# A change to a kernel

A Trainium2 kernel in raw Bass. Each change is traced through the code before it is run; then its result is given, and at the end why.

## The inputs

From the reference program:

~~~python
kernel_name = 'mk_recurrent_d2_jaxref_r8_4f5700'
~~~

The reference program's inputs, by name, type and shape:

~~~text
L0_attn_x: float32 [16, 256, 128]
L0_attn_Wq: float32 [128, 512]
L0_attn_Wk: float32 [128, 512]
L0_attn_Wv: float32 [128, 128]
L0_attn_Wg: float32 [128, 128]
L0_attn_Wgk1: float32 [128, 16]
L0_attn_Wgk2: float32 [16, 512]
L0_attn_bgk2: float32 [512]
L0_attn_Wo: float32 [128, 128]
L0_attn_gnw: float32 [32]
L0_ffn_Wg: float32 [8, 128]
L0_ffn_W1: float32 [8, 512, 128]
L0_ffn_b1: float32 [8, 512]
L0_ffn_Wo: float32 [128, 256]
L0_ffn_bo: float32 [128]
L1_attn_w_qkv: float32 [128, 384]
L1_attn_w_proj: float32 [128, 128]
L1_ffn_router_w: float32 [16, 128]
L1_ffn_router_bias: float32 [16]
L1_ffn_bank_mag: float32 [16, 128, 256]
L1_ffn_bank_freq: float32 [16, 128, 256]
L1_ffn_bank_phase: float32 [16, 256]
L1_ffn_bank_down: float32 [16, 256, 128]
L1_ffn_norm_w: float32 [128]
~~~

## The kernel

This version passes the check below. Parts that the changes do not touch are left out, as marked.

~~~python
import concourse.bass as bass
from concourse import mybir
from contextlib import ExitStack
F32 = mybir.dt.float32
BF16 = mybir.dt.bfloat16
I32 = mybir.dt.int32
ACT = mybir.ActivationFunctionType
ALU = mybir.AluOpType
AX = mybir.AxisListType.X
BLOCKED = "blocked"
NT = 32
NB = 16
NG = 8
E0, E1 = 8, 16
G0, G1 = 18, 20
TWO_PI = 6.2831845
INV2PI = 0.15915494309189535
MAGIC = 12582912.0
SETS = {"exp_and_others": (ACT.Exp, ACT.Tanh), "natural_log_exp_and_others": (ACT.Exp, ACT.Ln), "silu_and_others": (ACT.Tanh, ACT.Sin)}
TABLED = (ACT.Exp, ACT.Tanh, ACT.Ln, ACT.Sin)
class Tok:
    def __init__(self, sem=None, val=None, at=0.0):
        self.sem, self.val, self.at, self.used, self.queued = sem, val, at, False, False
class Op:
    def __init__(self, e, ws, f, tok, inc, us, more, func, stream, n):
        self.e, self.ws, self.f, self.tok, self.inc, self.us, self.more = e, ws, f, tok, inc, us, more
        self.func, self.stream, self.n, self.below = func, stream, n, 0.0
class Queues:
    ENG = ("pe", "act", "dve", "pool", "sp")
    def __init__(self, nc, ctx):
        self.sem = {e: ctx.enter_context(nc.semaphore(f"done_{e}")) for e in self.ENG}
        self.ops = []
        self.q = {e: [] for e in self.ENG}
        self.rings = {}
        self.clock = {e: 0.0 for e in self.ENG}
        self.latest, self.stream = 0.0, -1
        self.nc, self.ctx = nc, ctx
    def _flat(self, waits):
        ws = []
        for w in waits:
            ws += w if isinstance(w, (list, tuple)) else [w]
        return ws
    def _add(self, e, ws, f, tok, inc, us, more, func=None):
        begin = max([self.clock[e]] + [w.at + 0.15 for w in ws])
        self.clock[e] = begin + us
        tok.at = begin + us + more
        self.latest = max(self.latest, tok.at)
        self.ops.append(Op(e, ws, f, tok, inc, us, more, func, self.stream, len(self.ops)))
        return tok
    def op(self, e, f, *waits, us=0.2, func=None):
        return self._add(e, self._flat(waits), f, Tok(self.sem[e]), 1, us, 0.1 if e == "pe" else 0.0, func)
    def dma(self, e, f, ring, n, *waits, us=0.6, more=2.0):
        r = self.rings.setdefault(ring, [[], 0])
        if len(r[0]) < n:
            r[0].append([self.ctx.enter_context(self.nc.semaphore(f"dma_{ring}{len(r[0])}")), None])
        slot = r[0][r[1] % n]
        r[1] += 1
        ws = self._flat(([slot[1]] if slot[1] else [],) + waits)
        t = Tok(slot[0], (slot[1].val if slot[1] else 0) + 16)
        slot[1] = t
        return self._add(e, ws, f, t, 16, us, more)
    def order(self):
        of = {id(o.tok): o for o in self.ops}
        before, last = {}, {}
        for o in self.ops:
            before[o.n] = last.get((o.e, o.stream))
            last[o.e, o.stream] = o
        for o in reversed(self.ops):
            o.below += o.us + o.more
            for w in o.ws:
                p = of[id(w)]
                p.below = max(p.below, o.below + 0.15)
            p = before[o.n]
            if p:
                p.below = max(p.below, o.below - p.more)
        left = {e: [o for o in self.ops if o.e == e] for e in self.ENG}
        clock = {e: 0.0 for e in self.ENG}
        table = None
        best = {e: None for e in self.ENG}
        stale = set(self.ENG)
        waiting = {}
        for o in self.ops:
            for w in o.ws:
                waiting.setdefault(id(w), set()).add(o.e)
        look = 200
        slack = 0.3
        while True:
            for e in stale:
                seen, found = set(), None
                for i, o in enumerate(left[e][:look]):
                    if o.stream in seen:
                        continue
                    seen.add(o.stream)
                    if not all(w.queued for w in o.ws):
                        continue
                    at = max([clock[e]] + [w.at + 0.15 for w in o.ws])
                    load = 1.28 if o.func in TABLED and table not in SETS_OF[o.func] else 0.0
                    k = (max(at + load - clock[e] - slack, 0.0), -o.below)
                    if found is None or k < found[0]:
                        found = (k, i, o, at, load)
                best[e] = found
            c = [(f[3], e) for e, f in best.items() if f]
            if not c:
                break
            e = min(c)[1]
            _, i, o, at, load = best[e]
            del left[e][i]
            clock[e] = at + load + o.us
            if load:
                table = SETS_OF[o.func][0]
            o.tok.at = clock[e] + o.more
            o.tok.queued = True
            self.q[e].append(o)
            stale = {e} | waiting.get(id(o.tok), set())
        assert not any(left.values())
        self.end = max(clock.values())
        for e in ("act", "dve", "pool"):
            own = [o for o in self.q[e] if o.inc == 1]
            for a, b in zip(own, own[2:]):
                b.ws = b.ws + [a.tok]
        for o in self.ops:
            for w in o.ws:
                w.used = True
            if o.inc == 16:
                o.tok.used = True
    def count(self):
        for e in self.ENG:
            n = 0
            for o in self.q[e]:
                if o.inc == 1 and o.tok.used:
                    n += 1
                    o.tok.val = n
    def tables(self):
        funcs = [(i, o.func) for i, o in enumerate(self.q["act"]) if o.func in TABLED]
        loads, have = {}, None
        for k, (i, f) in enumerate(funcs):
            if have and f in SETS[have]:
                continue
            def serves(name):
                return next((m for m in range(k, len(funcs)) if funcs[m][1] not in SETS[name]), len(funcs))
            have = loads[i] = max(SETS_OF[f], key=serves)
        return loads
    def write(self, e, eng):
        seen = {}
        loads = self.tables() if e == "act" else {}
        for i, o in enumerate(self.q[e]):
# ... lines 147 to 157 left out
            if o.tok.used:
                ins.then_inc(o.tok.sem, o.inc)
SETS_OF = {f: [n for n, fs in SETS.items() if f in fs] for f in TABLED}
class Bank:
    def __init__(self, t):
        self.t, self.held, self._free = t, False, []
    @property
    def free(self):
        return self._free
    @free.setter
    def free(self, toks):
        self._free, self.held = toks, False
class Buf:
    def __init__(self, ap, free=()):
        self.ap, self.free = ap, list(free)
def build(nc, A, out):
    ctx = ExitStack()
    with ctx:
        Q = Queues(nc, ctx)
        op, dma = Q.op, Q.dma
        words = 53200
        arena = ctx.enter_context(nc.sbuf_tensor("arena", [128, words], F32))
        at = [0]
        def sb(n, dt=F32):
            w = n if dt in (F32, I32) else (n + 1) // 2
            o = at[0]
            at[0] += w
            assert at[0] <= words, at[0]
            v = arena[:, o:o + w]
            return v if dt == F32 else v.bitcast(dt)
        banks = [Bank(ctx.enter_context(nc.psum_tensor(f"bank{i}", [128, 512], F32))) for i in range(8)]
        def take(r=None):
            b = min((b for b in banks if not b.held), key=lambda b: max([w.at for w in b.free], default=0.0))
            b.held = True
            return b
        pe_rate = 1200
        def mm(o, l, r, *w, start=True, stop=True):
            us = max(64, r.free_size()) / pe_rate * (4 if r.dtype == F32 else 1)
            return op("pe", lambda e: e.matmul(o, l, r, start=start, stop=stop, skip_group_check=True), *w, us=us)
        def tr(o, i, ident, *w):
            return op("pe", lambda e: e.transpose(o, i, ident), *w, us=0.055)
        def act(o, i, f, *w, scale=1.0, bias=0.0):
            us = 0.08 + i.free_size() * 0.00083
            if not isinstance(bias, float):
                us += 0.09
            if f == ACT.Copy:
                return op("act", lambda e: e.activation(o, i, f, scale=scale), *w, us=us)
            return op("act", lambda e: e.activation(o, i, f, scale=scale, bias=bias), *w, us=us, func=f)
        def cost(eng, a):
            return 0.07 + a.free_size() * (0.00104 if eng == "dve" else 0.002)
        def tt(o, a, b, f, *w, eng="dve"):
            return op(eng, lambda e: e.tensor_tensor(o, a, b, f), *w, us=cost(eng, o))
        def ts(o, a, s1, s2, f1, f2, *w, eng="dve"):
            if s2 is None:
                return op(eng, lambda e: e.tensor_scalar(o, a, s1, None, f1), *w, us=cost(eng, o))
            return op(eng, lambda e: e.tensor_scalar(o, a, s1, s2, f1, f2), *w, us=cost(eng, o))
        def stt(o, a, s, b, f1, f2, *w):
            return op("dve", lambda e: e.scalar_tensor_tensor(o, a, s, b, f1, f2), *w, us=cost("dve", o))
        def cp(o, i, *w, eng="dve"):
            return op(eng, lambda e: e.tensor_copy(o, i), *w, us=cost(eng, o))
        def red(o, i, f, *w, negate=None):
            if negate:
                return op("dve", lambda e: e.tensor_reduce(o, i, AX, f, negate=True), *w, us=cost("dve", i))
            return op("dve", lambda e: e.tensor_reduce(o, i, AX, f), *w, us=cost("dve", i))
        def power(o, i, n, *w):
            return op("pool", lambda e: e.tensor_tensor(o, i, half[:, 0:n], ALU.pow), *w, t_half, us=0.3 + 0.17 * n)
        def recip(o, i, *w):
            return op("dve", lambda e: e.reciprocal(o, i), *w, us=0.1 + 0.007 * i.free_size())
        def fill(o, v, *w):
            return op("pool", lambda e: e.memset(o, v), *w, us=cost("pool", o))
        def bc(ap, axis, shape):
            return ap.unsqueeze(axis).to_broadcast(shape)
        def load(o, i, *w, us=0.6, more=2.5):
            return dma("sp", lambda e: e.dma_start(o, i), "ld", 24, *w, us=us, more=more)
        x = sb(4096).rearrange("p (t d) -> p t d", t=NT)
        xn = sb(4096).rearrange("p (t d) -> p t d", t=NT)
        xnT = sb(4096)
        s_all = sb(4096).rearrange("p (t d) -> p t d", t=NT)
        o_all = s_all
        cst = sb(128 * 6 + 24 + 64 + 80 + 1)
        ident, tri, ones = cst[:, 0:128], cst[:, 128:256], cst[:, 256:384]
# ... lines 239 to 284 left out
        oT = Buf(sb(512))
        gscr = Buf(sb(512))
        X1 = at[0]
        at[0] = X0
        MF = sb(16384, BF16).rearrange("p (z c) -> p z c", z=2)
        stage1 = [Buf(sb(1024)) for _ in range(2)]
        rsc1 = Buf(arena[:, at[0]:at[0] + 6144])
        DN = sb(4096)
# ... lines 293 to 299 left out
        at[0] = X1
# ... lines 301 to 309 left out
        at[0] = X1
        bufQs = Buf(sb(1024, BF16).rearrange("p (u c) -> p u c", u=2))
        bufKs = Buf(sb(1024, BF16).rearrange("p (u c) -> p u c", u=2))
# ... lines 313 to 315 left out
        PT = [Buf(sb(3072)) for _ in range(2)]
        ry = Buf(sb(32))
        yt = Buf(sb(256))
        yT = Buf(sb(256))
        at[0] = max(Y1, at[0])
        xTb = [Buf(sb(1024, BF16).rearrange("p (z c) -> p z c", z=2)) for _ in range(2)]
        xs = [nc.dram_tensor(f"xs{l}", (G * 512, 128), F32).ap() for l, G in enumerate((G0, G1))]
        ys = [nc.dram_tensor(f"ys{l}", (G * 512, 128), F32).ap() for l, G in enumerate((G0, G1))]
# ... lines 324 to 335 left out
        t_one = [fill(g1T[b].ap[0:32, :], 1.0) for b in range(2)]
# ... lines 337 to 342 left out
        t_ngTb = cp(negTb, negmT_c, t_cst)
        def split(dst, src, st, tok0, n=1024):
            done = []
            for c in range(src.shape[1] // n):
# ... lines 347 to 357 left out
        def weights0():
            tw1.extend((yield from split(W1, A["W1"], stage0, [], 512)))
        zt = [[], []]
        def zeros():
            while len(tw1) < 8:
                yield BLOCKED
            for l, G in enumerate((G0, G1)):
                v = xs[l].rearrange("(p r) d -> p (r d)", p=128)
                n = G * 512
                for o in range(0, n, 1024):
                    m = min(1024, n - o)
                    zt[l].append(dma("sp", lambda e, v=v, o=o, m=m: e.dma_start(v[:, o:o + m], zero[:, 0:m]), "zf", 20, t_zero))
                    yield
# ... lines 371 to 374 left out
        def norm(l, g, ready, free):
# ... lines 376 to 388 left out
            t = power(rs, va, 4, t)
            t = tt(xo, xo, bc(rs, 2, [128, 4, 128]), ALU.mult, t)
            t_n[l][g] = t
            yield
            b = take("B2")
            for k in range(4):
                t2 = tr(b.t[:, 128 * k:128 * k + 128], xn[:, 4 * g + k, :], ident, t, t_cst, b.free)
            t2 = act(xnT[:, 512 * g:512 * g + 512], b.t[:, :], ACT.Copy, t2, free)
            b.free = [t2]
            t_xT[l][g] = t2
            yield
        res, scat, ydone, tab = {}, {}, {}, {}
        def route(l, E, rs_):
            R = rs_.ap
            free = rs_.free
            o = [0]
            def s(n, dt=F32):
                w = n if dt == F32 else (n + 1) // 2
                v = R[:, o[0]:o[0] + w]
                o[0] += w
                return v if dt == F32 else v.bitcast(dt)
            n = NT * E
            L3 = s(n).rearrange("p (t e) -> p t e", e=E)
# ... lines 412 to 425 left out
            O = s(2 * n, BF16)
            Oem = O.rearrange("p (e k t) -> p e k t", e=E, k=2)
            tO = []
            for k in range(2):
# ... lines 430 to 432 left out
                t = red(ix, cand, ALU.max, t)
                t = tt(cand, bc(rev[E], 1, sh), bc(ix, 2, sh), ALU.is_equal, t)
                t2 = cp(Oem[:, :, k, :].rearrange("p e t -> p t e"), cand, t)
                tO.append(t2)
                yield
                if k == 0:
                    if l == 0:
                        cexp = s(n).rearrange("p (t e) -> p t e", e=E)
                        td = tt(cexp, L3, bc(m[0], 2, sh), ALU.subtract, t2)
                        t_e = act(cexp, cexp, ACT.Exp, td)
                    t = stt(L3, cand, -1e30, L3, ALU.mult, ALU.add, t2)
            N = 64 * E
            nh = N // 2
            cu, to, inc = s(N), s(N), s(N)
            for lhs, tl, dst in ((trib, t_trib, cu), (onesb, t_onb, to)):
                for i in range(2):
                    c = take("B2")
                    t = mm(c.t[:, 0:nh], lhs, O[:, nh * i:nh * i + nh], tO, tl, c.free)
                    t = act(dst[:, nh * i:nh * i + nh], c.t[:, 0:nh], ACT.Copy, t)
                    c.free = [t]
            t_to = t
            onesc = s(N)
            t = fill(onesc, 1.0, free)
            yield
            t = op("dve", lambda e: e.tensor_tensor_scan(inc, onesc, to, 0.0, ALU.mult, ALU.add), t, t_to, us=2.2)
            t_ex = tt(inc, inc, to, ALU.subtract, t)
            to3 = to.rearrange("p (e b) -> p e b", e=E)
            ne, nt_, en = s(E), s(E), s(E)
            t = red(ne, to3, ALU.add, t_ex)
            sh2 = [128, E, 64]
            t = tt(to3, bc(ne, 2, sh2), bc(thr, 1, sh2), ALU.is_gt, t)
            t = red(nt_, to3, ALU.add, t)
            t = op("dve", lambda e: e.tensor_tensor_scan(en, onesc[:, 0:E], nt_, 0.0, ALU.mult, ALU.add), t)
            t_en = t
            t = tt(nt_, en, nt_, ALU.subtract, t)
# ... lines 468 to 523 left out
        def scatter(l):
            while len(zt[l]) < (G0, G1)[l] // 2:
                yield BLOCKED
            toks = []
            for t_ in range(NT):
                for k in range(2):
                    toks.append(dma("pool", lambda e, t_=t_, k=k: e.indirect_dma_start(
                        xs[l][:, :], bass.IndirectOffsetOnAxis(ap=slot_i[l][:, 32 * k + t_:32 * k + t_ + 1], axis=0),
                        xn[:, t_, :], None), "sc", 16, res[l], t_n[l][t_ // 4], zt[l], us=1.05, more=2.5))
                if t_ % 4 == 3:
                    yield
            scat[l] = toks
        s_tok = [[None] * NG, [None] * NG]
        n1, n2 = [0], [0]
        part_of = {}
        def gla1():
            for b in range(NB):
                i2 = b % 2
                while t_xT[0][b // 2] is None or n2[0] < b - 1:
                    yield BLOCKED
                cols = slice(256 * b, 256 * b + 256)
                tx = t_xT[0][b // 2]
                k = take("A1")
                t = mm(k.t[0:16, 0:256], Wgk1, xnT[:, cols], tx, t_gk1, k.free)
                G = g1T[i2]
                t_g1 = act(G.ap[0:16, :], k.t[0:16, 0:256], ACT.Copy, t, t_one, G.free)
                k.free = [t_g1]
                yield
                e, r = bufE, bufR
                for hp in range(2):
                    k = take("A1")
                    for h in range(2):
                        hh = 2 * hp + h
                        t = mm(k.t[:, 256 * h:256 * h + 256], Wgk2[0:17, 128 * hh:128 * hh + 128], G.ap[0:17, :], t_g1, t_gk2, k.free)
                    hs = slice(512 * hp, 512 * hp + 512)
                    t_a = act(e.ap[:, hs], k.t[:, :], ACT.Abs, t, e.free)
# ... lines 560 to 569 left out
                P, N = bufP[i2], bufN
# ... lines 571 to 584 left out
                for hp in range(2):
                    hs = slice(512 * hp, 512 * hp + 512)
                    k = take("A1")
                    for h in range(2):
                        hh = 2 * hp + h
                        t = mm(k.t[:, 256 * h:256 * h + 256], Wk[:, 128 * hh:128 * hh + 128], xnT[:, cols], t_wk, k.free)
                    t_k = tt(ki.ap[:, hs], k.t[:, :], N.ap[:, hs], ALU.mult, t, t_N, ki.free)
                    k.free = [t_k]
                    yield t
                N.free = [t_k]
                v = bufV[i2]
                k = take("A1")
                for u in range(2):
                    t = mm(k.t[:, 256 * u:256 * u + 256], xnT[:, 256 * b + 128 * u:256 * b + 128 * u + 128], Wvg, t_wvg, k.free)
                kv = k.t[:, :].rearrange("p (u z c) -> p u z c", u=2, z=2)
                v3 = v.ap.rearrange("p (u c) -> p u c", u=2)
                t_v = act(v3, kv[:, :, 0, :], ACT.Copy, t, v.free)
                gr = gring[b // 2 % 2]
                gv = gr.ap.rearrange("p (w u c) -> p w u c", w=2, u=2)[:, b % 2]
                t_g = act(gv, kv[:, :, 1, :], ACT.Copy, t, gr.free if b % 2 == 0 else [])
                k.free = [t_g]
                part_of[b] = (t_q, t_k, t_v, t_g)
                n1[0] = b + 1
                yield t
        def gla2():
            for b in range(NB):
                while n1[0] <= b or len(zt[1]) < G1 // 2:
                    yield BLOCKED
                i2 = b % 2
                t_q, t_k, t_v, t_g = part_of[b]
                P, qg, ki, v, AT, kT = bufP[i2], bufQ[i2], bufK[i2], bufV[i2], bufAT, bufKT
                q4 = qg.ap.rearrange("p (h c) -> p h c", h=4)
                k4 = ki.ap.rearrange("p (h c) -> p h c", h=4)
                for u in range(2):
                    us = slice(128 * u, 128 * u + 128)
                    k = take("A2")
                    for h in range(4):
                        t_tr = tr(k.t[:, 128 * h:128 * h + 128], k4[:, h, us], ident, t_k, t_cst, k.free)
                    t_kT = act(kT.ap[:, 512 * u:512 * u + 512], k.t[:, :], ACT.Copy, t_tr, kT.free)
                    k.free = [t_kT]
                    yield t_tr
                for u in range(2):
                    us = slice(128 * u, 128 * u + 128)
                    k = take("A2")
                    for h in range(4):
                        t = mm(k.t[:, 128 * h:128 * h + 128], k4[:, h, us], q4[:, h, us], t_q, t_k, k.free)
                    t_A = tt(AT.ap[:, 512 * u:512 * u + 512].rearrange("p (h c) -> p h c", h=4),
                             k.t[:, :].rearrange("p (h c) -> p h c", h=4), bc(maskA, 1, [128, 4, 128]), ALU.mult, t, AT.free, t_cst)
                    k.free = [t_A]
                    yield t
# ... lines 635 to 643 left out
                S = bufS
# ... lines 645 to 662 left out
                for u in range(2):
                    for h in range(4):
                        oc = slice(128 * u + 32 * h, 128 * u + 32 * h + 32)
                        t = mm(k.t[:, oc], AT.ap[:, 512 * u + 128 * h:512 * u + 128 * h + 128], v.ap[:, 128 * u + 32 * h:128 * u + 32 * h + 32],
                               t_A, t_v, k.free, stop=False)
                        for c in range(2):
                            n = 2 * u + c
                            if n:
                                t = mm(k.t[64 * c:64 * c + 64, oc], q4[:, h, 64 * n:64 * n + 64], S.ap[:, 128 * (n - 1) + 32 * h:128 * (n - 1) + 32 * h + 32],
                                       t_S[n - 1], start=False, stop=True)
                AT.free, v.free, S.free, qg.free = [t], [t], [t], [t]
                t_o = act(o_all[:, 2 * b:2 * b + 2, :], k.t[:, 0:256].rearrange("p (u c) -> p u c", u=2), ACT.Copy, t, *zt)
                k.free = [t_o]
                n2[0] = b + 1
                yield
                if b % 2 == 0:
                    continue
                g = b // 2
                of = o_all[:, 4 * g:4 * g + 4, :].rearrange("p t d -> p (t d)")
                o8 = of.rearrange("p (a c) -> p a c", c=32)
                gr = gring[g % 2]
                s3 = gscr.ap
                ms = ostats[:, 16 * g:16 * g + 16]
                t = act(s3, of, ACT.Square, t_o, gscr.free)
                t = red(ms, s3.rearrange("p (a c) -> p a c", c=32), ALU.add, t)
                t = ts(ms, ms, 1.0 / 32, 1e-5, ALU.mult, ALU.add, t)
                t = power(ms, ms, 16, t)
                te = act(s3, gr.ap, ACT.Tanh, t, t_g, scale=0.5)
                yield
                t = tt(o8, o8, bc(ms, 2, [128, 16, 32]), ALU.mult, t)
                te = stt(s3, s3, 1.0, gr.ap, ALU.add, ALU.mult, te)
                t = tt(of, of, s3, ALU.mult, te, t)
                gscr.free = [t]
                gr.free = [te]
                yield
                k = take("A2")
                for c in range(4):
                    t2 = tr(k.t[:, 128 * c:128 * c + 128], o_all[:, 4 * g + c, :], ident, t, k.free)
                t3 = act(oT.ap, k.t[:, :], ACT.Copy, t2, oT.free)
                k.free = [t3]
                yield
                k = take("A2")
                for c in range(4):
                    t2 = mm(k.t[:, 128 * c:128 * c + 128], oT.ap[:, 128 * c:128 * c + 128], Wo, t3, t_wos, k.free)
                oT.free = [t2]
                t4 = act(of, k.t[:, :], ACT.Copy, t2)
                k.free = [t4]
                s_tok[0][g] = t4
                yield
        up_done = [0, 0]
        h_tok = {}
        def rows(l, g, xsb):
            b = xsb[g % 2]
            src = xs[l][512 * g:512 * g + 512, :].rearrange("(j p) d -> p j d", p=128)
            return dma("sp", lambda e: e.dma_start(b.ap.rearrange("p (j d) -> p j d", j=4), src), "xs", 2, scat[l], b.free)
        def turn(l, g, xsb, ld):
            k = take("B2")
            for j in range(4):
                t = tr(k.t[:, 128 * j:128 * j + 128], xsb[g % 2].ap[:, 128 * j:128 * j + 128], ident, ld, k.free)
            xsb[g % 2].free = [t]
            b = xTb[g % 2]
            t = act(b.ap[:, 0, :], k.t[:, :], ACT.Copy, t, b.free)
            t = tt(b.ap[:, 1, :], k.t[:, :], b.ap[:, 0, :], ALU.subtract, t)
            k.free = [t]
            return t
        def up(l, E, W, g, j, k, *w):
            b = xTb[g % 2]
            c4 = slice(128 * j, 128 * j + 128)
            def f(e):
                v = e.value_load(ei[l][0:1, 4 * g + j:4 * g + j + 1], min_val=0, max_val=E - 1)
                for c in range(4):
                    hi = W[:, 0, bass.DynSlice(v * 512 + 128 * c, 128)]
                    lo = W[:, 1, bass.DynSlice(v * 512 + 128 * c, 128)]
                    o = k.t[:, 128 * c:128 * c + 128]
                    e.matmul(o, hi, b.ap[:, 0, c4], start=True, stop=False, skip_group_check=True)
                    e.matmul(o, hi, b.ap[:, 1, c4], start=False, stop=False, skip_group_check=True)
                    r = e.matmul(o, lo, b.ap[:, 0, c4], start=False, stop=True, skip_group_check=True)
                return r
            return op("pe", f, *w, us=0.9)
        def store(l, g, k, yb, t):
            y = yb[g % 2]
            t = cp(y.ap, k.t[:, :], t, y.free)
            k.free = [t]
            dst = ys[l][512 * g:512 * g + 512, :].rearrange("(j p) d -> p j d", p=128)
            t = dma("sp", lambda e: e.dma_start(dst, y.ap.rearrange("p (j d) -> p j d", j=4)), "ys", 8, t)
            y.free = [t]
            return t
        def ffn0_up():
            while 0 not in scat:
                yield BLOCKED
            while len(tw1) < 8:
# ... lines 754 to 807 left out
        x_tok = [[None] * NG, [None] * NG]
        got_of = {}
        def fetch(l, g):
            sc = cbuf[g % 2]
            Y = sc.ap.rearrange("p (k t d) -> p k t d", k=2, t=4)
            got = []
            for t_ in range(4 * g, 4 * g + 4):
                for k in range(2):
                    got.append(dma("pool", lambda e, t_=t_, k=k: e.indirect_dma_start(
                        Y[:, k, t_ % 4, :], None, ys[l][:, :],
                        bass.IndirectOffsetOnAxis(ap=slot_i[l][:, 32 * k + t_:32 * k + t_ + 1], axis=0)),
                        "ga", 16, ydone[l], sc.free, us=1.05, more=2.5))
            got_of[l, g] = got
        def fetches(l):
            while l not in ydone:
                yield BLOCKED
            if l == 0:
                cbuf[0].free = tab[0]
            for g in range(NG):
                while g >= 2 and x_tok[l][g - 2] is None:
                    yield BLOCKED
                fetch(l, g)
                yield
        def comb(l, g):
# ... lines 832 to 834 left out
            Y = sc.ap.rearrange("p (k t d) -> p k t d", k=2, t=4)
# ... lines 836 to 869 left out
        def mha_init():
            l0y = ydone[0]
            for b in (bufQs, bufKs, *bufQK, *bufQ2, *bufVe, *PT, ry, yt, yT):
                b.free = list(l0y)
            t1 = fill(bufQs.ap, 0.0, l0y)
            t2 = fill(bufKs.ap, 1.0, l0y)
            t3 = [fill(b.ap, 1.0, l0y) for b in bufVe]
            return t1, t2, t3
        def mha1():
            while 0 not in ydone:
                yield BLOCKED
            t_qs0, t_ks0, t_ve = mha_init()
            for b in range(NB):
                while t_xT[1][b // 2] is None or m2[0] < b - 1:
                    yield BLOCKED
                QK = bufQK[b % 2]
                V = bufVe[b % 2]
                for u in range(2):
                    tl = 2 * b + u
                    k = take("A1")
                    t = mm(k.t[:, 0:384], xnT[:, 128 * tl:128 * tl + 128], Wqkv, t_xT[1][b // 2], t_qkv, k.free)
                    pq = k.t[:, 0:128].rearrange("p (h c) -> p h c", h=16)
                    pk = k.t[:, 128:256].rearrange("p (h c) -> p h c", h=16)
                    q = bufQs.ap[:, u, :].rearrange("p (h z c) -> p h z c", h=16, z=4)
                    kk = bufKs.ap[:, u, :].rearrange("p (h y z c) -> p h y z c", h=16, y=2, z=2)
                    sh = [128, 16, 2, 8]
                    t1 = act(q[:, :, 0:2, :], bc(pq, 2, sh), ACT.Copy, t, bufQs.free, t_qs0)
                    t2 = act(kk[:, :, :, 0, :], bc(pk, 2, sh), ACT.Copy, t, bufKs.free, t_ks0)
                    t3 = act(V.ap[:, u, :, 0:8], k.t[:, 256:384].rearrange("p (h c) -> p h c", h=16), ACT.Copy, t, V.free, t_ve)
                    t4 = tt(q[:, :, 2, :], pq, q[:, :, 0, :], ALU.subtract, t1, t3)
                    t5 = tt(kk[:, :, 0, 1, :], pk, kk[:, :, 0, 0, :], ALU.subtract, t2, t3)
                    pv = k.t[:, 256:384].rearrange("p (h c) -> p h c", h=16)
                    t3 = tt(V.ap[:, u, :, 8:16], pv, V.ap[:, u, :, 0:8], ALU.subtract, t3)
                    k.free = [t3]
                    yield
                    k = take("A1")
                    kb = k.t[:, :].bitcast(BF16)
                    for z, src in ((0, bufQs), (1, bufKs)):
                        for g in range(4):
                            t = tr(kb[:, 512 * z + 128 * g:512 * z + 128 * g + 128], src.ap[:, u, 128 * g:128 * g + 128], identb, t4, t5, t_idb, k.free)
                    t6 = cp(QK.ap[:, :, :, 128 * u:128 * u + 128], kb.rearrange("p (z g q) -> p z g q", z=2, g=4), t, QK.free)
                    k.free = [t6]
                    yield
                bufKs.free = [t]
                tm = []
                for u, rnd in ((0, 0), (1, 0), (1, 1)):
                    gs = range(4) if u == 0 else range(2 * rnd, 2 * rnd + 2)
                    w = 128 * (u + 1)
                    for i0 in (0, 2):
                        two = [(i, take("A1")) for i in (i0, i0 + 1)]
                        for n, g in enumerate(gs):
                            for i, k in two:
                                p = slice(32 * i, 32 * i + 24)
                                mm(k.t[:, w * n:w * n + w], QK.ap[p, 0, g, 128 * u:128 * u + 128], QK.ap[p, 1, g, 0:w], t6, k.free,
                                   start=(n == 0), stop=False)
                        for i, k in two:
                            kv = k.t[:, :].rearrange("p (n c) -> p n c", c=w)
                            tp = t = mm(kv[:, :, w - 128:w], identb, bc(negb, 1, [128, len(gs), 128]), t_ngb, start=False)
                            mo = bufQs.ap[:, u, :].rearrange("p (g i c) -> p g i c", g=4, i=4)[:, gs[0]:gs[0] + len(gs), i, 24]
                            t = red(mo, kv, ALU.max, t, negate=True)
                            k.free = [t]
                            tm.append(t)
                        yield tp
                Q2 = bufQ2[b % 2]
                k = take("A1")
                kb = k.t[:, :].bitcast(BF16)
                for u in range(2):
                    for g in range(4):
                        t = tr(kb[:, 256 * g + 128 * u:256 * g + 128 * u + 128], bufQs.ap[:, u, 128 * g:128 * g + 128], identb, tm, k.free)
                t7 = act(Q2.ap, kb.rearrange("p (g q) -> p g q", g=4), ACT.Copy, t, Q2.free)
                k.free = [t7]
                bufQs.free = [t]
                m_of[b] = (t6, t7, t3)
                m1[0] = b + 1
                yield
        pt_of, pv = {}, [0]
        def mha2():
            sc = 8 ** -0.5
            for b in range(NB):
                while m1[0] <= b:
                    yield BLOCKED
                t6, t7, t_v = m_of[b]
                KT, Q2 = bufQK[b % 2].ap[:, 1], bufQ2[b % 2].ap
                for r in range(2):
                    while pv[0] < 2 * b + r - 1:
                        yield BLOCKED
                    B = PT[r]
                    P = (B.ap[:, 0:2048].rearrange("p (i g q) -> p i g q", g=2, i=4),
                         B.ap[:, 2048:3072].rearrange("p (i g q) -> p i g q", g=2, i=4))
                    te = []
                    for kt in range(2):
                        w = 256 - 128 * kt
                        for i0 in (0, 2):
# ... lines 963 to 968 left out
                            for i, k in two:
                                kv = k.t[:, 0:2 * w].rearrange("p (n c) -> p n c", c=w)
                                t = mm(kv[:, :, 0:128], identb, bc(negTb, 1, [128, 2, 128]), t_ngTb, start=False)
                                t2 = act(P[kt][:, i], kv, ACT.Exp, t, B.free, scale=sc)
                                k.free = [t2]
                                te.append(t2)
                            yield t
                    if r == 1:
                        bufQK[b % 2].free = [t]
                        bufQ2[b % 2].free = [t]
                    pt_of[b, r] = te
        def mha3():
            while len(tmf) < 8 or t_xT[1][NG - 1] is None:
                yield BLOCKED
            for z in stage1:
                z.free = z.free + tmf
            for b in range(NB):
                V = bufVe[b % 2]
                for r in range(2):
                    while (b, r) not in pt_of:
                        yield BLOCKED
                    t_v = m_of[b][2]
                    te = pt_of[b, r]
                    B = PT[r]
                    P = (B.ap[:, 0:2048], B.ap[:, 2048:3072])
                    lows = (stage1[r], nscr)
                    L = (stage1[r].ap.bitcast(BF16), nscr.ap.bitcast(BF16))
# ... lines 996 to 1023 left out
                    y4 = yt.ap.rearrange("p (u h c) -> p u h c", u=2, h=16)[:, :, 8 * r:8 * r + 8, :]
                    t1 = recip(r3, ov[:, :, :, 16:17].rearrange("p u h o -> p u (h o)"), t, ry.free if r == 0 else [])
                    t2 = cp(y4, ov[:, :, :, 8:16], t, yt.free if r == 0 else [])
                    t2 = tt(y4, y4, ov[:, :, :, 0:8], ALU.add, t2)
                    ko.free = [t2]
                    t2 = tt(y4, y4, bc(r3, 3, [128, 2, 8, 8]), ALU.mult, t1, t2)
                    yield
                ry.free = [t2]
                m2[0] = b + 1
                k = take("A3")
                for u in range(2):
                    t = tr(k.t[:, 128 * u:128 * u + 128], yt.ap[:, 128 * u:128 * u + 128], ident, t2, k.free)
                yt.free = [t]
                t3 = act(yT.ap, k.t[:, 0:256], ACT.Copy, t, yT.free)
                k.free = [t3]
                yield
                k = take("A3")
                for u in range(2):
                    t = mm(k.t[:, 128 * u:128 * u + 128], yT.ap[:, 128 * u:128 * u + 128], Wproj, t3, t_proj, k.free)
                yT.free = [t]
                t4 = act(s_all[:, 2 * b:2 * b + 2, :].rearrange("p t d -> p (t d)"), k.t[:, 0:256], ACT.Copy, t, x_tok[0][b // 2])
                k.free = [t4]
                if b % 2:
                    s_tok[1][b // 2] = t4
                yield
        tmf, t_dn = [], []
        def weights1():
            while s_tok[0][NG - 1] is None:
                yield BLOCKED
            for b in stage1:
                b.free = [s_tok[0][NG - 1]]
            tmf.extend((yield from split(MF, A["MF"], stage1, [s_tok[0][NG - 1]])))
            while 1 not in tab or t_w[1] is None:
                yield BLOCKED
            t_dn.append(load(DN, A["DN"], rsc1.free))
        up1 = [0, 0]
        def ffn1_up():
# ... lines 1061 to 1072 left out
            for g in range(G1):
                while up1[1] < g - 1:
                    yield BLOCKED
                T, U, R = tb[g % 2], ub[g % 2], rbuf[g % 2]
# ... lines 1077 to 1094 left out
        def ffn1_mid():
            for g in range(G1):
                while up1[0] <= g:
                    yield BLOCKED
                T, U, R = tb[g % 2].ap, ub[g % 2].ap, rbuf[g % 2].ap
# ... lines 1100 to 1124 left out
                    def down(e, k=k, j=j, g=g):
                        v = e.value_load(ei[1][0:1, 4 * g + j:4 * g + j + 1], min_val=0, max_val=E1 - 1)
                        for c in range(2):
                            h0 = 256 * j + 128 * c
                            m = e.matmul(k.t[:, 128 * j:128 * j + 128], tb[g % 2].ap[:, h0:h0 + 128],
                                         DN[:, bass.DynSlice(v * 256 + 128 * c, 128)], start=(c == 0), stop=(c == 1), skip_group_check=True)
                        return m
# ... lines 1132 to 1138 left out
        def first():
            for g in range(NG):
                yield from norm(0, g, [t_x[g]], [])
            yield from route(0, E0, rsc0)
            yield from scatter(0)
        def mid():
            for g in range(NG):
                while x_tok[0][g] is None:
                    yield BLOCKED
                yield from norm(1, g, [x_tok[0][g]], scat[0] + [s_tok[0][g]])
            rsc1.free = [s_tok[0][NG - 1]]
            late["ph"] = load(phe[0:16, :], A["phase"], cbuf[1].free)
            yield from route(1, E1, rsc1)
            cbuf[1].free = tab[1]
            yield from scatter(1)
        def combs(l, odd):
            for g in range(odd, NG, 2):
                yield from comb(l, g)
        def last():
            od = out.rearrange("(t p) d -> p t d", p=128)
            for g in range(NG):
                while x_tok[1][g] is None:
                    yield BLOCKED
                dma("sp", lambda e, g=g: e.dma_start(od[:, 4 * g:4 * g + 4, :], x[:, 4 * g:4 * g + 4, :]), "out", 8, x_tok[1][g])
# ... lines 1163 to 1184 left out
        def prelude():
            yield
            late["wo0"] = load(Wo0, A["Wo0"])
            late["bo"] = load(bo_b, A["bo"])
            late["qkv"] = load(Wqkv, A["Wqkv"])
            late["proj"] = load(Wproj, A["Wproj"])
            late["rb"] = load(rb, A["rb"])
            late["nw"] = load(nw, A["nw"])
# ... lines 1193 to 1196 left out
        rsc0.free = []
# ... lines 1198 to 1203 left out
        def _(eng):
            Q.write("pe", eng)
        @block.scalar
        def _(eng):
            Q.write("act", eng)
        @block.vector
        def _(eng):
            Q.write("dve", eng)
        @block.gpsimd
        def _(eng):
            Q.write("pool", eng)
        @block.sync
        def _(eng):
            Q.write("sp", eng)
            for t in ends:
                eng.wait_ge(t.sem, t.val)
def _layout(v):
    import numpy as np
# ... lines 1222 to 1229 left out
    a["gnw"] = c(np.tile(v["L0_attn_gnw"], 4)[:, None])
# ... lines 1231 to 1252 left out
def kernel(**inputs):
# ... lines 1254 to 1259 left out
    for name, a in _layout({k: np.asarray(z) for k, z in inputs.items()}).items():
        arrays[f"in_{name}"] = a
        aps[name] = nc.dram_tensor(f"in_{name}", a.shape, mb.dt.from_np(a.dtype), kind="ExternalInput").ap()
    out = nc.dram_tensor("out_x", (4096, 128), mb.dt.float32, kind="ExternalOutput").ap()
# ... lines 1264 to 1267 left out
~~~

## The check

Each version is built for the chip and then run in the instruction-level simulator with its race detector on. The run must end, and the outputs must be finite and agree with the reference within bounds. A version can fail by a data race, a semaphore race, a deadlock, NaN or inf, wrong values, a read of memory that it has not written, or a refusal by the build. The simulator fills memory that was never written with NaN and refuses most reads of bytes that still belong to an earlier tile.

## Change 1, to the kernel above

~~~diff
--- before.py
+++ after.py
@@ -25,6 +25,7 @@
     def __init__(self, e, ws, f, tok, inc, us, more, func, stream, n):
         self.e, self.ws, self.f, self.tok, self.inc, self.us, self.more = e, ws, f, tok, inc, us, more
         self.func, self.stream, self.n, self.below = func, stream, n, 0.0
+        self.other = None
 class Queues:
     ENG = ("pe", "act", "dve", "pool", "sp")
     def __init__(self, nc, ctx):
@@ -49,6 +50,10 @@
         return tok
     def op(self, e, f, *waits, us=0.2, func=None):
         return self._add(e, self._flat(waits), f, Tok(self.sem[e]), 1, us, 0.1 if e == "pe" else 0.0, func)
+    def either(self, e, f, us, e2, f2, us2, *waits):
+        t = self.op(e, f, *waits, us=us)
+        self.ops[-1].other = (e2, f2, us2)
+        return t
     def dma(self, e, f, ring, n, *waits, us=0.6, more=2.0):
         r = self.rings.setdefault(ring, [[], 0])
         if len(r[0]) < n:
@@ -73,7 +78,7 @@
             p = before[o.n]
             if p:
                 p.below = max(p.below, o.below - p.more)
-        left = {e: [o for o in self.ops if o.e == e] for e in self.ENG}
+        left = {e: [o for o in self.ops if o.e == e or o.other and o.other[0] == e] for e in self.ENG}
         clock = {e: 0.0 for e in self.ENG}
         table = None
         best = {e: None for e in self.ENG}
@@ -81,7 +86,7 @@
         waiting = {}
         for o in self.ops:
             for w in o.ws:
-                waiting.setdefault(id(w), set()).add(o.e)
+                waiting.setdefault(id(w), set()).update((o.e, o.other[0]) if o.other else (o.e,))
         look = 200
         slack = 0.3
         while True:
@@ -90,7 +95,8 @@
                 for i, o in enumerate(left[e][:look]):
                     if o.stream in seen:
                         continue
-                    seen.add(o.stream)
+                    if not o.other:
+                        seen.add(o.stream)
                     if not all(w.queued for w in o.ws):
                         continue
                     at = max([clock[e]] + [w.at + 0.15 for w in o.ws])
@@ -104,14 +110,29 @@
                 break
             e = min(c)[1]
             _, i, o, at, load = best[e]
-            del left[e][i]
+            stale = {e}
+            if o.other:
+                e2, f2, us2 = o.other
+                here, there = (e, o.e) if e == e2 else (e, e2)
+                us = {o.e: o.us, e2: us2}
+                if max(clock[there], at) + us[there] < at + us[here] - 0.05:
+                    e = there
+                    at = max(clock[there], at)
+                if e == e2:
+                    o.e, o.f, o.us, o.tok.sem = e2, f2, us2, self.sem[e2]
+                for z in (here, there):
+                    left[z].remove(o)
+                    stale.add(z)
+                load = 0.0
+            else:
+                left[e].remove(o)
             clock[e] = at + load + o.us
             if load:
                 table = SETS_OF[o.func][0]
             o.tok.at = clock[e] + o.more
             o.tok.queued = True
             self.q[e].append(o)
-            stale = {e} | waiting.get(id(o.tok), set())
+            stale |= waiting.get(id(o.tok), set())
         assert not any(left.values())
         self.end = max(clock.values())
         for e in ("act", "dve", "pool"):
@@ -225,6 +246,9 @@
             return op("dve", lambda e: e.reciprocal(o, i), *w, us=0.1 + 0.007 * i.free_size())
         def fill(o, v, *w):
             return op("pool", lambda e: e.memset(o, v), *w, us=cost("pool", o))
+        def move(o, i, *w):
+            return Q.either("act", lambda e: e.activation(o, i, ACT.Copy), 0.08 + i.free_size() * 0.00083,
+                            "dve", lambda e: e.tensor_copy(o, i), cost("dve", o), *w)
         def bc(ap, axis, shape):
             return ap.unsqueeze(axis).to_broadcast(shape)
         def load(o, i, *w, us=0.6, more=2.5):
@@ -393,7 +417,7 @@
             b = take("B2")
             for k in range(4):
                 t2 = tr(b.t[:, 128 * k:128 * k + 128], xn[:, 4 * g + k, :], ident, t, t_cst, b.free)
-            t2 = act(xnT[:, 512 * g:512 * g + 512], b.t[:, :], ACT.Copy, t2, free)
+            t2 = move(xnT[:, 512 * g:512 * g + 512], b.t[:, :], t2, free)
             b.free = [t2]
             t_xT[l][g] = t2
             yield
@@ -444,13 +468,14 @@
             N = 64 * E
             nh = N // 2
             cu, to, inc = s(N), s(N), s(N)
+            t_to = []
             for lhs, tl, dst in ((trib, t_trib, cu), (onesb, t_onb, to)):
                 for i in range(2):
                     c = take("B2")
                     t = mm(c.t[:, 0:nh], lhs, O[:, nh * i:nh * i + nh], tO, tl, c.free)
-                    t = act(dst[:, nh * i:nh * i + nh], c.t[:, 0:nh], ACT.Copy, t)
+                    t = move(dst[:, nh * i:nh * i + nh], c.t[:, 0:nh], t)
                     c.free = [t]
-            t_to = t
+                    t_to.append(t)
             onesc = s(N)
             t = fill(onesc, 1.0, free)
             yield
@@ -546,7 +571,7 @@
                 k = take("A1")
                 t = mm(k.t[0:16, 0:256], Wgk1, xnT[:, cols], tx, t_gk1, k.free)
                 G = g1T[i2]
-                t_g1 = act(G.ap[0:16, :], k.t[0:16, 0:256], ACT.Copy, t, t_one, G.free)
+                t_g1 = move(G.ap[0:16, :], k.t[0:16, 0:256], t, t_one, G.free)
                 k.free = [t_g1]
                 yield
                 e, r = bufE, bufR
@@ -598,15 +623,16 @@
                     t = mm(k.t[:, 256 * u:256 * u + 256], xnT[:, 256 * b + 128 * u:256 * b + 128 * u + 128], Wvg, t_wvg, k.free)
                 kv = k.t[:, :].rearrange("p (u z c) -> p u z c", u=2, z=2)
                 v3 = v.ap.rearrange("p (u c) -> p u c", u=2)
-                t_v = act(v3, kv[:, :, 0, :], ACT.Copy, t, v.free)
+                t_v = move(v3, kv[:, :, 0, :], t, v.free)
                 gr = gring[b // 2 % 2]
                 gv = gr.ap.rearrange("p (w u c) -> p w u c", w=2, u=2)[:, b % 2]
-                t_g = act(gv, kv[:, :, 1, :], ACT.Copy, t, gr.free if b % 2 == 0 else [])
+                t_g = move(gv, kv[:, :, 1, :], t, t_v, gr.free if b % 2 == 0 else [])
                 k.free = [t_g]
                 part_of[b] = (t_q, t_k, t_v, t_g)
                 n1[0] = b + 1
                 yield t
         def gla2():
+            t_o = [None, None]
             for b in range(NB):
                 while n1[0] <= b or len(zt[1]) < G1 // 2:
                     yield BLOCKED
@@ -615,13 +641,14 @@
                 P, qg, ki, v, AT, kT = bufP[i2], bufQ[i2], bufK[i2], bufV[i2], bufAT, bufKT
                 q4 = qg.ap.rearrange("p (h c) -> p h c", h=4)
                 k4 = ki.ap.rearrange("p (h c) -> p h c", h=4)
+                t_kT = []
                 for u in range(2):
                     us = slice(128 * u, 128 * u + 128)
                     k = take("A2")
                     for h in range(4):
                         t_tr = tr(k.t[:, 128 * h:128 * h + 128], k4[:, h, us], ident, t_k, t_cst, k.free)
-                    t_kT = act(kT.ap[:, 512 * u:512 * u + 512], k.t[:, :], ACT.Copy, t_tr, kT.free)
-                    k.free = [t_kT]
+                    t_kT.append(move(kT.ap[:, 512 * u:512 * u + 512], k.t[:, :], t_tr, kT.free))
+                    k.free = [t_kT[u]]
                     yield t_tr
                 for u in range(2):
                     us = slice(128 * u, 128 * u + 128)
@@ -671,8 +698,8 @@
                                 t = mm(k.t[64 * c:64 * c + 64, oc], q4[:, h, 64 * n:64 * n + 64], S.ap[:, 128 * (n - 1) + 32 * h:128 * (n - 1) + 32 * h + 32],
                                        t_S[n - 1], start=False, stop=True)
                 AT.free, v.free, S.free, qg.free = [t], [t], [t], [t]
-                t_o = act(o_all[:, 2 * b:2 * b + 2, :], k.t[:, 0:256].rearrange("p (u c) -> p u c", u=2), ACT.Copy, t, *zt)
-                k.free = [t_o]
+                t_o[b % 2] = move(o_all[:, 2 * b:2 * b + 2, :], k.t[:, 0:256].rearrange("p (u c) -> p u c", u=2), t, *zt)
+                k.free = [t_o[b % 2]]
                 n2[0] = b + 1
                 yield
                 if b % 2 == 0:
@@ -698,14 +725,14 @@
                 k = take("A2")
                 for c in range(4):
                     t2 = tr(k.t[:, 128 * c:128 * c + 128], o_all[:, 4 * g + c, :], ident, t, k.free)
-                t3 = act(oT.ap, k.t[:, :], ACT.Copy, t2, oT.free)
+                t3 = move(oT.ap, k.t[:, :], t2, oT.free)
                 k.free = [t3]
                 yield
                 k = take("A2")
                 for c in range(4):
                     t2 = mm(k.t[:, 128 * c:128 * c + 128], oT.ap[:, 128 * c:128 * c + 128], Wo, t3, t_wos, k.free)
                 oT.free = [t2]
-                t4 = act(of, k.t[:, :], ACT.Copy, t2)
+                t4 = move(of, k.t[:, :], t2)
                 k.free = [t4]
                 s_tok[0][g] = t4
                 yield
@@ -721,7 +748,7 @@
                 t = tr(k.t[:, 128 * j:128 * j + 128], xsb[g % 2].ap[:, 128 * j:128 * j + 128], ident, ld, k.free)
             xsb[g % 2].free = [t]
             b = xTb[g % 2]
-            t = act(b.ap[:, 0, :], k.t[:, :], ACT.Copy, t, b.free)
+            t = move(b.ap[:, 0, :], k.t[:, :], t, b.free)
             t = tt(b.ap[:, 1, :], k.t[:, :], b.ap[:, 0, :], ALU.subtract, t)
             k.free = [t]
             return t
@@ -741,7 +768,7 @@
             return op("pe", f, *w, us=0.9)
         def store(l, g, k, yb, t):
             y = yb[g % 2]
-            t = cp(y.ap, k.t[:, :], t, y.free)
+            t = move(y.ap, k.t[:, :], t, y.free)
             k.free = [t]
             dst = ys[l][512 * g:512 * g + 512, :].rearrange("(j p) d -> p j d", p=128)
             t = dma("sp", lambda e: e.dma_start(dst, y.ap.rearrange("p (j d) -> p j d", j=4)), "ys", 8, t)
@@ -884,6 +911,7 @@
                     yield BLOCKED
                 QK = bufQK[b % 2]
                 V = bufVe[b % 2]
+                t6 = []
                 for u in range(2):
                     tl = 2 * b + u
                     k = take("A1")
@@ -893,9 +921,9 @@
                     q = bufQs.ap[:, u, :].rearrange("p (h z c) -> p h z c", h=16, z=4)
                     kk = bufKs.ap[:, u, :].rearrange("p (h y z c) -> p h y z c", h=16, y=2, z=2)
                     sh = [128, 16, 2, 8]
-                    t1 = act(q[:, :, 0:2, :], bc(pq, 2, sh), ACT.Copy, t, bufQs.free, t_qs0)
-                    t2 = act(kk[:, :, :, 0, :], bc(pk, 2, sh), ACT.Copy, t, bufKs.free, t_ks0)
-                    t3 = act(V.ap[:, u, :, 0:8], k.t[:, 256:384].rearrange("p (h c) -> p h c", h=16), ACT.Copy, t, V.free, t_ve)
+                    t1 = move(q[:, :, 0:2, :], bc(pq, 2, sh), t, bufQs.free, t_qs0)
+                    t2 = move(kk[:, :, :, 0, :], bc(pk, 2, sh), t, t1, bufKs.free, t_ks0)
+                    t3 = move(V.ap[:, u, :, 0:8], k.t[:, 256:384].rearrange("p (h c) -> p h c", h=16), t, t2, V.free, t_ve)
                     t4 = tt(q[:, :, 2, :], pq, q[:, :, 0, :], ALU.subtract, t1, t3)
                     t5 = tt(kk[:, :, 0, 1, :], pk, kk[:, :, 0, 0, :], ALU.subtract, t2, t3)
                     pv = k.t[:, 256:384].rearrange("p (h c) -> p h c", h=16)
@@ -907,8 +935,8 @@
                     for z, src in ((0, bufQs), (1, bufKs)):
                         for g in range(4):
                             t = tr(kb[:, 512 * z + 128 * g:512 * z + 128 * g + 128], src.ap[:, u, 128 * g:128 * g + 128], identb, t4, t5, t_idb, k.free)
-                    t6 = cp(QK.ap[:, :, :, 128 * u:128 * u + 128], kb.rearrange("p (z g q) -> p z g q", z=2, g=4), t, QK.free)
-                    k.free = [t6]
+                    t6.append(move(QK.ap[:, :, :, 128 * u:128 * u + 128], kb.rearrange("p (z g q) -> p z g q", z=2, g=4), t, QK.free))
+                    k.free = [t6[u]]
                     yield
                 bufKs.free = [t]
                 tm = []
@@ -936,7 +964,7 @@
                 for u in range(2):
                     for g in range(4):
                         t = tr(kb[:, 256 * g + 128 * u:256 * g + 128 * u + 128], bufQs.ap[:, u, 128 * g:128 * g + 128], identb, tm, k.free)
-                t7 = act(Q2.ap, kb.rearrange("p (g q) -> p g q", g=4), ACT.Copy, t, Q2.free)
+                t7 = move(Q2.ap, kb.rearrange("p (g q) -> p g q", g=4), t, Q2.free)
                 k.free = [t7]
                 bufQs.free = [t]
                 m_of[b] = (t6, t7, t3)
@@ -982,6 +1010,7 @@
                 yield BLOCKED
             for z in stage1:
                 z.free = z.free + tmf
+            t4_0 = None
             for b in range(NB):
                 V = bufVe[b % 2]
                 for r in range(2):
@@ -1034,17 +1063,18 @@
                 for u in range(2):
                     t = tr(k.t[:, 128 * u:128 * u + 128], yt.ap[:, 128 * u:128 * u + 128], ident, t2, k.free)
                 yt.free = [t]
-                t3 = act(yT.ap, k.t[:, 0:256], ACT.Copy, t, yT.free)
+                t3 = move(yT.ap, k.t[:, 0:256], t, yT.free)
                 k.free = [t3]
                 yield
                 k = take("A3")
                 for u in range(2):
                     t = mm(k.t[:, 128 * u:128 * u + 128], yT.ap[:, 128 * u:128 * u + 128], Wproj, t3, t_proj, k.free)
                 yT.free = [t]
-                t4 = act(s_all[:, 2 * b:2 * b + 2, :].rearrange("p t d -> p (t d)"), k.t[:, 0:256], ACT.Copy, t, x_tok[0][b // 2])
+                t4 = move(s_all[:, 2 * b:2 * b + 2, :].rearrange("p t d -> p (t d)"), k.t[:, 0:256], t, x_tok[0][b // 2])
                 k.free = [t4]
                 if b % 2:
-                    s_tok[1][b // 2] = t4
+                    s_tok[1][b // 2] = [t4_0, t4]
+                t4_0 = t4
                 yield
         tmf, t_dn = [], []
         def weights1():
~~~

### Trace

1. Hunks in order.
- `Op.other`, `either`: an op may carry a second engine, function and cost.
- `left`, `waiting`: such an op is listed under both engines.
- `if not o.other: seen.add(o.stream)`: an unready either-op no longer holds back its stream.
- Selection: the op may be switched to `there`; `o.e, o.f, o.us, o.tok.sem` are rewritten and it leaves both lists.
- `move`: ACT Copy or DVE `tensor_copy`.
- Call sites: `xnT` in norm; `cu`/`to` in route; `g1T`, `v`, `gring` in gla1; `kT`, `o_all`, `oT`, `of` in gla2; `xTb` in turn; `y` in store; `bufQs`, `bufKs`, `V`, `QK`, `Q2` in mha1; `yT`, `s_all` in mha3.
- Token lists: `t_to`, `t_o`, `t_kT`, `t6`, `[t4_0, t4]`.

2. Scheduler bookkeeping. Take a move with o.e = "act", other "dve", best found on act. `here, there = (e, e2)`. If dve finishes over 0.05 earlier, `e = there`, and then `e == e2` rewrites the op. Found on dve, `there` is `o.e`, read before the rewrite; a switch back to act leaves the op untouched. Both lists drop it, and both engines become stale, so neither keeps it in `best`. `left[z].remove(o)` compares by identity. The final `assert not any(left.values())` has no leftover from this path.

3. Can the schedule deadlock? An op is queued only if `all(w.queued for w in o.ws)`, so each wait points to something placed earlier in one global sequence. The added `b.ws + [a.tok]` points back on the same queue. No cycle can form. Progress holds too: the earliest unplaced op in emission order heads its list and its waits are placed.

4. Semaphores. `count` runs over `self.q[e]` and numbers tokens per queue after placement; `tok.sem` was changed at placement. A moved op thus increments `done_dve` and is counted in dve's queue. A wait for count n requires all earlier counted increments on that engine. Whether `write` reads anything else is left out.

5. What did stream order supply that is now lost? Non-either ops still add their stream to `seen`, so they remain ordered among themselves per engine. Only pairs involving a move lose order, so each that conflicts needs a token or a chain of waits.

6. norm: `move(xnT..., t2, free)`. For l=1, `free` holds `s_tok[0][g]`. That t4 waits Wo matmuls, back through oT, `o_all`, and the AT·v matmuls that wait `t_v`, which followed the Wvg read of `xnT`. Closed.

7. route: four moves, l=0 halves of 256, l=1 halves of 512. Formerly the last one stood for all; now `t_to` collects four and the scan waits `t, t_to`, so later use of `cu` or `to` after the scan is covered.

8. gla1 `t_g1`: the four matmuls of the two hp passes wait `t_g1`; the write waits `t_one, G.free`. The place where `G.free` is set is left out.

9. gla1 `t_v`, `t_g` read one bank. Could ACT and DVE collide there? The Trainium skill's PSUM page says reads by two engines of one bank and quadrant collide too. `move(gv, ..., t, t_v, ...)` orders them, and `k.free = [t_g]` covers both.

10. WAR on `gring`: for odd b the wait is `[]`, formerly held by ACT order after even b. Take b=5, g=2, slot 0, last used by g=0 whose tail is in gla2 b=1. t_v(5) waits `v.free` of bufV[1], the matmul of gla2 b=3. On PE that follows, in the same stream, the transposes of g=0, which wait `tt(of, of, s3, ..., te, t)`, and hence the stt reading `gr`. PE ops are not either-ops, so the order stands. Then t_g(5) waits t_v(5). Closed.

11. RAW on `gring`: `te = act(s3, gr.ap, ACT.Tanh, t, t_g)` uses the odd block's t_g only, yet reads the even half. For g=0, is t_g(0) ordered before te? No direct token does it. If t_g(0) is on ACT, `t` passes through the Square on ACT, whose count includes t_g(0) if queued earlier; if on DVE, `t` passes through `red(ms)` on DVE, whose count includes t_g(0) if queued earlier. `k.free = [t_g]` also makes the bank's next PE user wait for it, and with eight banks and at least a dozen takes by gla1 b=1 and gla2 b=0 and 1, that user comes early, often in a gla stream. t_g(0) is ready a whole block before the Square of both t_o. A miss needs the greedy order to starve a ready op for that long. Possible in principle, not certain; it stays open as the main risk.

12. gla2 `t_kT`: list of two, `k.free = [t_kT[u]]` stays flat. The readers of kT are partly left out; a list passed as a wait is expanded by `_flat`, one level.

13. `t_o`: at odd b both entries belong to this group (b=0,1; 6,7; 14,15). `_flat` copies the tokens at the call, so later overwrite of the list does not matter. Square waits both, and everything after chains from it.

14. `move(of, ...)`: waits the Wo matmuls, which wait t3, which waits all four transposes reading `o_all`. s_tok[0][g] remains a single Tok, so `scat[0] + [s_tok[0][g]]` and `rsc1.free` stay flat. weights1's reuse of the gla area hangs on s_tok[0][7]; all moved writes there are consumed before it, t_g(14) as in step 11.

15. turn and store: in turn the tt waits the move before reading the same bank, and `k.free=[t]` is that tt. Store waits `y.free`, its DMA waits the move. PSUM to SBUF, fp32 or bf16 output: legal on both engines, since the PSUM page allows reads by both.

16. mha1, bank shared by six reads: t2 waits t1, t3 waits t2; t4 waits t1 and t3; t5 waits t2 and t3; the last tt waits t3. The three tts keep DVE stream order, so `k.free = [t3]` covers all. No two engines overlap. m_of's t3 is the u=1 tt, which follows the u=0 tt on DVE; each waited its own V move. Closed.

17. `t6`: both QK halves; score matmuls wait the list, and read 0:256 only at u=1 anyway. bf16 PSUM reads are already made by t7 on ACT. Red into column 24 of bufQs follows the matmuls, hence t6, hence the first transposes. mha2's use of t6 is left out.

18. mha3: t4(b) waits x_tok[0][b//2]. For odd b, `[t4_0, t4]` holds both blocks, e.g. b=7 holds those of 6 and 7. Comb's use is left out; nested in another list it would break `_flat`, passed directly it expands.

19. Weighing. Lost implicit orders are replaced by tokens nearly everywhere, and no bank is read by two engines unordered. The riskiest new access is te reading the even half of `gr`; it rests on `k.free = [t_g]` and the early placement on ACT or DVE rather than on its own wait. That probably holds in the schedule built. The forecast is a pass, with a data race as the alternative.

Verdict before the run: it passes the check (chance of passing: 74 in 100).

### Result

The version passed the check.

## Why change 1 passed

A near version failed with a data race:

~~~text
PsumBankConflict: PSUM bank conflict (core 0): DVE READ(bank3) and the earlier Activation READ(bank3) both use PSUM bank 3, partitions 0-31, and nothing orders them: the earlier instruction is Activation instruction #43 and engine DVE is only synchronized with Activation instructions through #41.
Prior Instruction I-18811 : ACT Activation wait:S[done_act]>=41 out=[dt.float32@arena_set+37810:[[53200, 128], [1, 256]]] in=[dt.float32@bank3_set:[[512, 128], [256, 2], [1, 128]], 0, 1, 0] func=ActivationFunctionType.Copy  update:S[done_act]++1
[cut]
~~~

From that version to this one (the hunks that bear on the fault; 10 others are left out):

~~~diff
--- before.py
+++ after.py
@@ -626,5 +627,5 @@
                 gr = gring[b // 2 % 2]
                 gv = gr.ap.rearrange("p (w u c) -> p w u c", w=2, u=2)[:, b % 2]
-                t_g = move(gv, kv[:, :, 1, :], t, gr.free if b % 2 == 0 else [])
+                t_g = move(gv, kv[:, :, 1, :], t, t_v, gr.free if b % 2 == 0 else [])
                 k.free = [t_g]
                 part_of[b] = (t_q, t_k, t_v, t_g)
@@ -919,6 +923,6 @@
                     sh = [128, 16, 2, 8]
                     t1 = move(q[:, :, 0:2, :], bc(pq, 2, sh), t, bufQs.free, t_qs0)
-                    t2 = move(kk[:, :, :, 0, :], bc(pk, 2, sh), t, bufKs.free, t_ks0)
-                    t3 = move(V.ap[:, u, :, 0:8], k.t[:, 256:384].rearrange("p (h c) -> p h c", h=16), t, V.free, t_ve)
+                    t2 = move(kk[:, :, :, 0, :], bc(pk, 2, sh), t, t1, bufKs.free, t_ks0)
+                    t3 = move(V.ap[:, u, :, 0:8], k.t[:, 256:384].rearrange("p (h c) -> p h c", h=16), t, t2, V.free, t_ve)
                     t4 = tt(q[:, :, 2, :], pq, q[:, :, 0, :], ALU.subtract, t1, t3)
                     t5 = tt(kk[:, :, 0, 1, :], pk, kk[:, :, 0, 0, :], ALU.subtract, t2, t3)
~~~

The place that could break most easily is the gla1 bank `k`, which two moves read: `t_v` takes `kv[:, :, 0, :]` and `t_g` takes `kv[:, :, 1, :]`. Before the change both were ACT copies on one queue, and that alone kept them apart. As moves, either may go to DVE. In this version `t_g = move(gv, kv[:, :, 1, :], t, t_v, ...)` orders the second after the first, wherever each runs.

The near version lacks `t_v` in that call. Its message names an Activation Copy reading bank3 as `[256, 2], [1, 128]`, which is the shape of one half of `kv`, and a DVE READ of the same bank that "nothing orders". The DVE instruction is cut off; it is likely `t_g`, with the Activation read being `t_v`.

The deciding rule is in the message and on the PSUM page of the Trainium skill: two engines on one bank and quadrant must be ordered, reads against reads included.

The `t1`, `t2`, `t3` moves in mha1 share a bank in the same way. They are chained by the added `t1` and `t2` waits; no run of a version that lacks only those is shown.

On a chip. No chip run of this version is shown, and a pass in the simulator leaves that open.

The trace in hindsight. The forecast was right. Step 9 decided it: it asked whether ACT and DVE could read one bank together and closed that with the `t_v` wait. Step 16 did the same for mha1. 

Step 11 left open whether `te` sees the even half of `gr`, since only the odd block's `t_g` is waited on. The pass shows that order held in the schedule built; no printed token forces it for every schedule.

Steps 4, 8, 12, 17 and 18 rest partly on left-out lines: `write`, `G.free`, the readers of `kT`, mha2 and comb. The pass shows that the new token lists were accepted there.

To carry over. When copies that read one PSUM bank and quadrant may be moved from a single engine to either of two, check that something, such as a wait or a chain of waits, orders each pair of readers that may run on different engines, because read against read also conflicts.
